# A change to a kernel

A Trainium2 kernel in raw Bass. Each change is traced through the code before it is run; then its result is given, and at the end why.

## The inputs

From the reference program:

~~~python
kernel_name = 'mk_gnn_preln_d4_gnn_r16_4f8170'
~~~

The reference program's inputs, by name, type and shape:

~~~text
x: float32 [625, 512]
src: int32 [20000]
dst: int32 [20000]
edge_attr_4: float32 [20000, 4]
edge_attr_64: float32 [20000, 64]
edge_attr_8: float32 [20000, 8]
edge_type_8: int32 [20000]
edge_weight: float32 [20000]
L0_gnn_W: float32 [512, 1024]
L0_gnn_b: float32 [512]
L1_gnn_basis0: float32 [4, 512, 512]
L1_gnn_comp0: float32 [8, 4]
L1_gnn_bias0: float32 [512]
L1_gnn_loop0: float32 [512, 512]
L1_gnn_basis1: float32 [4, 512, 512]
L1_gnn_comp1: float32 [8, 4]
L1_gnn_bias1: float32 [512]
L1_gnn_loop1: float32 [512, 512]
L2_gnn_W_up0: float32 [128, 128]
L2_gnn_W_up1: float32 [128, 128]
L2_gnn_W_mlp1: float32 [8, 64]
L2_gnn_W_mlp2: float32 [64, 64]
L2_gnn_W_mlp3: float32 [64, 64]
L2_gnn_W_mlp4: float32 [64, 512]
L2_gnn_W_out0: float32 [256, 128]
L2_gnn_W_out1: float32 [256, 128]
L3_gnn_W1: float32 [1088, 512]
L3_gnn_b1: float32 [512]
L3_gnn_W2: float32 [512, 512]
L3_gnn_b2: float32 [512]
L3_gnn_W3: float32 [1024, 512]
L3_gnn_b3: float32 [512]
L3_gnn_W4: float32 [512, 512]
L3_gnn_b4: float32 [512]
L3_gnn_gamma: float32 [512]
L3_gnn_beta: float32 [512]
~~~

## The kernel

This version passes the check below. Parts that the changes do not touch are left out, as marked.

~~~python
import numpy as np
import concourse.bass as bass
from concourse import mybir
from contextlib import ExitStack
FP32 = mybir.dt.float32
BF16 = mybir.dt.bfloat16
FP16 = mybir.dt.float16
I32 = mybir.dt.int32
U32 = mybir.dt.uint32
ALU = mybir.AluOpType
ACT = mybir.ActivationFunctionType
AX = mybir.AxisListType
P = 128
NODES, D, EDGES = 625, 512, 20000
NB, BN = 5, 125
EP = 125
EC = EDGES // EP
TG = 4
SG = TG * P
RING = 4
NG = (EDGES + NB * (SG - 1)) // SG
# ... lines 22 to 24 left out
A64, A8, SMALL, SRC, DST = 0, 64, 72, 77, 78
Y, WEIGHT = 0, 4
RELS, BASES = 8, 4
MUL, HID = 128, 64
CELL = 16
# ... lines 30 to 33 left out
PT = 2 * NI
# ... lines 35 to 37 left out
COEFS = 2 * BASES
# ... lines 39 to 43 left out
    def __init__(self, nc, args, out):
        self.nc, self.inp, self.out = nc, args, out
        self.keep = ExitStack()
    def sb(self, name, shape, dt=FP32, ctx=None):
        return (ctx or self.keep).enter_context(self.nc.sbuf_tensor(name, shape, dt))
def constants(pg):
    nc = pg.nc
    pg.iota_free = pg.sb("iota_free", [P, P])
    pg.iota_src = pg.sb("iota_src", [P, PW], FP16)
    pg.iota_lane = pg.sb("iota_lane", [P, PT], BF16)
    pg.iota16 = pg.sb("iota16", [P, P], BF16)
    pg.lane_no = pg.sb("lane_no", [P, 1])
    pg.ident = pg.sb("ident", [P, P])
    pg.ones = pg.sb("ones", [P, P])
    pg.ident16 = pg.sb("ident16", [P, P], BF16)
    pg.before = pg.sb("before", [P, P])
    pg.ln2 = pg.sb("ln2", [P, 1])
    pg.record = pg.sb("slot_record", [P, NT, 4])
    pg.src_row = pg.sb("src_row", [P, NT], U32)
    pg.dst_in_block = pg.sb("dst_in_block", [P, NT])
    pg.block_of_tile = pg.sb("block_of_tile", [P, NT])
    pg.block_of_group = pg.sb("block_of_group", [1, NG], I32)
    pg.slot_row = pg.sb("slot_row", [EP, EC], U32)
    pg.x = pg.sb("x", [BN, NB, D])
    pg.h_room = pg.sb("h", [P, NB, D])
    pg.h = pg.h_room[0:BN, :, :]
    pg.hT = pg.sb("hT", [P, D // P, NODES])
    pg.sorted = nc.dram_tensor("sorted_records", [NT * P, RECORD], FP32).ap()
    pg.pair_keep, pg.pair_once = ExitStack(), ExitStack()
    pg.pairs = pg.sb("pairs", [P, NB, COEFS + 1, PW], ctx=pg.pair_keep)
    pg.edge_record = pg.sb("edge_record", [P, LANDED, RECORD], ctx=pg.pair_keep)
    pg.pair_src = pg.sb("pair_src", [P, PT], ctx=pg.pair_once)
    pg.pair_cell = pg.sb("pair_cell", [P, PT, CELL], BF16, pg.pair_once)
    pg.pair_high = pg.sb("pair_high", [P, PT, COEFS + 1], BF16, pg.pair_once)
    pg.pair_rest = pg.sb("pair_rest", [P, PT, COEFS], FP16, pg.pair_once)
    pg.pair_lane = pg.sb("pair_lane", [EP, EC], ctx=pg.pair_once)
    pg.pair_tile = pg.sb("pair_tile", [EP, EC], ctx=pg.pair_once)
    pg.key_part = pg.sb("key_part", [EP, 2, EC], ctx=pg.pair_once)
    pg.weight_part = pg.sb("weight_part", [EP, 3, EC], ctx=pg.pair_once)
    pg.late_ends = pg.sb("late_ends", [EP, EC - EARLY, 2], ctx=pg.pair_once)
    pg.column_of_item = pg.sb("column_of_item", [1, NI], I32, pg.pair_once)
    room = pg.pairs[:, :, :, :].rearrange("p s n d -> p (s n d)")
    late, rank, empty = (EC - EARLY) * RECORD, EC * BUCKETS, NT * RECORD // 5
    pg.late_record = room[0:EP, 0:late].rearrange("p (j r) -> p j r", r=RECORD)
    pg.bucket_rank = room[0:EP, late:late + rank].rearrange("p (b j) -> p b j", j=EC)
    pg.blank = room[:, late + rank:late + rank + empty]
    halves = room[0:EP, late + rank + empty:late + rank + empty + rank].bitcast(BF16)
    pg.first_in_row = halves[:, 0:rank].rearrange("p (b j) -> p b j", j=EC)
    pg.bucket_mine = halves[:, rank:2 * rank].rearrange("p (b j) -> p b j", j=EC)
    used = late + rank + empty + rank
    pg.bucket_slot = room[0:EP, used:used + rank].rearrange("p (j b) -> p j b", b=BUCKETS)
    pg.emptied = pg.keep.enter_context(nc.semaphore("emptied"))
    pg.x_in = pg.keep.enter_context(nc.semaphore("x_in"))
    pg.record_in = pg.keep.enter_context(nc.semaphore("late_record_in"))
    pg.scattered = pg.keep.enter_context(nc.semaphore("record_scattered"))
    pg.arrived = [pg.keep.enter_context(nc.semaphore(f"arrived{b}")) for b in range(RING * TG)]
    pg.landed = [0] * (RING * TG)
    with nc.semaphore("filled") as filled, nc.Block() as block:
# ... lines 102 to 123 left out
def place_edges(pg):
    nc = pg.nc
    with ExitStack() as ctx:
        edge_values = pg.h_room[0:EP, :, :].rearrange("p b d -> p (b d)")[:, 0:14 * EC].rearrange("p (n j) -> p n j", j=EC)
        src, rel, dst, block_of, in_block, sub, low, weight, key1, slot, unit = (edge_values[:, n, :] for n in range(11))
# ... lines 129 to 194 left out
        def _(act):
            def fill(to, value):
                parts, size = to.shape
# ... lines 198 to 234 left out
            def link(ins):
                done[0] += 1
                ins.then_inc(sem["chain"], 1)
                dve.wait_ge(sem["chain"], done[0])
# ... lines 239 to 338 left out
def order_pairs(pg):
    nc = pg.nc
    with ExitStack() as ctx:
# ... lines 342 to 346 left out
        room = pg.h_room[:, :, :].rearrange("p b d -> p (b d)")
        masks = room[:, 0:RELS * PT].rearrange("p (r t) -> p r t", t=PT)
        rel, weight = (room[:, (RELS + n) * PT:(RELS + n + 1) * PT] for n in range(2))
        low = room[:, (RELS + 2) * PT:(RELS + 2) * PT + PT // 2].bitcast(BF16)
# ... lines 351 to 354 left out
        pg.minus_src = room_T[:, PT * COEFS:PT * (COEFS + 1)]
        coef = room_T[:, 0:PT * COEFS].rearrange("p (t n) -> p t n", n=COEFS)
        slots_ps = ctx.enter_context(nc.psum_tensor("pair_slots_ps", [P, 3, 512], FP32))
        lanes_hot, keys_hot, weights_hot, free, zeroed, placed, comp_in, chain = (
            ctx.enter_context(nc.semaphore(n)) for n in (
# ... lines 360 to 375 left out
        def _(pe):
            pe.sem_inc(free, 4)
# ... lines 378 to 396 left out
        def _(act):
# ... lines 398 to 407 left out
            pairs = pg.pairs[:, :, :, :].rearrange("p s n d -> p (s n d)")
            size = pairs.shape[1] // 4
# ... lines 410 to 413 left out
        def _(dve):
            done = [0]
            def link(ins):
                done[0] += 1
                ins.then_inc(chain, 1)
                dve.wait_ge(chain, done[0])
# ... lines 420 to 475 left out
def build_pairs(pg):
    nc = pg.nc
    ROUND = 4
    with ExitStack() as ctx:
        src_hot = pg.sb("src_hot", [P, 2, 2, PW], BF16, ctx)
        src_off = pg.sb("src_off", [P, PW], FP16, ctx)
        high = pg.sb("cell_high", [P, 2, 2, COEFS + 1, CELL], BF16, ctx)
        rest = pg.sb("cell_rest", [P, 2, 2, COEFS, CELL], FP16, ctx)
        ps = [ctx.enter_context(nc.psum_tensor(f"pairs_ps{h}", [P, 6, 256], FP32)) for h in range(2)]
        first_hot, off_made, second_hot, cells_made, used, added = (
            ctx.enter_context(nc.semaphore(f"pairs_{n}"))
# ... lines 487 to 495 left out
        def _(pe):
            pe.sem_inc(used, 2)
            with pe.Fori(0, NI // 2) as i:
                for h in range(2):
# ... lines 500 to 502 left out
                    for k in range(2):
# ... lines 504 to 507 left out
                        for sb in range(NB):
# ... lines 509 to 512 left out
                            last = nc.tensor.matmul(ps[h][:, sb, 0:COEFS * CELL], hot,
# ... lines 514 to 517 left out
        def _(pool):
            with pool.Fori(0, NI // 2) as i:
                for h in range(2):
# ... lines 521 to 524 left out
                    for to, of in ((high, pg.pair_high), (rest, pg.pair_rest)):
# ... lines 526 to 531 left out
        def _(act):
            act.sem_inc(second_hot, 1)
            with act.Fori(0, NI // 2) as i:
                for h in range(2):
                    g = 2 * i + h
                    act.wait_ge(second_hot, g + 1)
                    nc.scalar.activation(src_off[:, :], pg.iota_src[:, :], ACT.Abs,
                                         bias=pg.minus_src[:, bass.ds(2 * g + 1, 1)]).then_inc(off_made, 1)
                    act.wait_ge(off_made, g + 1)
                    act.wait_ge(used, g + 1)
                    nc.scalar.activation(src_hot[:, h, 1, :], src_off[:, :], ACT.Relu, bias=pg.ones[:, 0:1],
                                         scale=-1.0).then_inc(second_hot, 1)
            act.wait_ge(pg.record_in, 16)
            for n, column in enumerate((SRC, DST)):
                nc.scalar.copy(pg.edge_record[0:EP, 0:EC - EARLY, column], pg.late_ends[:, :, n])
        @block.vector
        def _(dve):
# ... lines 549 to 552 left out
            def add(g, h):
# ... lines 554 to 557 left out
                into = pg.pairs[:, :, :, bass.ds(at, CELL)]
                nc.vector.tensor_tensor(into, into, ps[h][:, 0:NB, 0:(COEFS + 1) * CELL]
                                        .rearrange("p s (n d) -> p s n d", d=CELL), ALU.add).then_inc(added, 1)
            dve.sem_inc(added, 2)
# ... lines 562 to 565 left out
                    add(ROUND * i + h, h % 2)
            operand(NI - 1, 1)
            add(NI - 2, 0)
            add(NI - 1, 1)
    pg.pair_once.close()
def gather_sems(pg, ctx, tag, ring=2):
    nc = pg.nc
    sems = {n: ctx.enter_context(nc.semaphore(f"{tag}_{n}")) for n in ("idx_copied", "gather_free", "passed")}
    sems["arrived"] = pg.arrived
    sems["before"] = list(pg.landed)
# ... lines 576 to 582 stand in the diff
        mv = pg.sb(f"{tag}_mv", [BN, NB, 2], ctx=ctx)
        sd = pg.sb(f"{tag}_sd", [BN, NB], ctx=ctx)
# ... lines 585 to 593 stand in the diff
            for b in range(NB):
                last = nc.vector.bn_stats(out=stats[:, b, :], in_=pg.x[:, b, :])
            last.then_inc(chain, 1)
            dve.wait_ge(chain, 1)
            for b in range(NB):
                last = nc.vector.bn_aggr(out=mv[:, b, :], in_=stats[:, b, :])
            last.then_inc(chain, 1)
            dve.wait_ge(chain, 2)
            nc.vector.tensor_scalar(sd[:, :], mv[:, :, 1], EPS, None, ALU.add).then_inc(var, 1)
            dve.wait_ge(root, 1)
            nc.vector.reciprocal(rs[:, :], sd[:, :]).then_inc(chain, 1)
# ... lines 605 to 613 stand in the diff
            nc.scalar.sqrt(sd[:, :], sd[:, :]).then_inc(root, 1)
            act.wait_ge(scaled, 1)
# ... lines 616 to 627 stand in the diff
                pe.wait_ge(normed, b + 1)
                if b >= 2:
                    pe.wait_ge(taken, b - 1)
                for f in range(D // P):
                    last = nc.tensor.transpose(ps[b % 2][:, f, 0:BN], pg.h[:, b, f * P:(f + 1) * P],
                                               pg.ident[0:BN, 0:BN])
                last.then_inc(turned, 1)
def transpose_nodes(pg, tag, src, dst, blocks_of_columns):
    nc = pg.nc
    with ExitStack() as ctx:
        ps = [ctx.enter_context(nc.psum_tensor(f"{tag}_ps{i}", [P, 4, P], FP32)) for i in range(2)]
        turned, taken = (ctx.enter_context(nc.semaphore(f"{tag}_{n}")) for n in ("turned", "taken"))
        block = ctx.enter_context(nc.Block())
        steps = [(b, f0) for b in range(NB) for f0 in range(0, blocks_of_columns, 4)]
        @block.tensor
        def _(pe):
            for n, (b, f0) in enumerate(steps):
                if n >= 2:
                    pe.wait_ge(taken, n - 1)
                for f in range(4):
                    last = nc.tensor.transpose(ps[n % 2][:, f, 0:BN], src[:, b, (f0 + f) * P:(f0 + f + 1) * P],
                                               pg.ident[0:BN, 0:BN])
                last.then_inc(turned, 1)
        @block.vector
        def _(dve):
            for n, (b, f0) in enumerate(steps):
                dve.wait_ge(turned, n + 1)
                nc.vector.tensor_copy(dst[:, f0:f0 + 4, b * BN:(b + 1) * BN], ps[n % 2][:, :, 0:BN]).then_inc(taken, 1)
def row_on_all(row, partitions):
    return row.rearrange("(a n) -> a n", a=1).broadcast_to([partitions, row.shape[0]])
def weight_rows(w):
    return w.rearrange("(f p) n -> p f n", p=P)
def node_stage(pg, tag, loads, products, finish, scalar_finish=None):
    nc = pg.nc
    with ExitStack() as ctx:
        ps = [ctx.enter_context(nc.psum_tensor(f"{tag}_ps{i}", [P, D], FP32)) for i in range(2)]
        loaded, made, taken, chain, half, given = (ctx.enter_context(nc.semaphore(f"{tag}_{n}"))
                                                   for n in ("loaded", "made", "taken", "chain", "half", "given"))
        block = ctx.enter_context(nc.Block())
        @block.sync
        def _(sp):
            for to, src in loads:
                sp.dma_start(to, src).then_inc(loaded, 16)
            sp.wait_ge(loaded, 16 * len(loads))
        @block.tensor
        def _(pe):
            pe.wait_ge(loaded, 16 * len(loads))
            for b in range(NB):
                if b >= 2:
                    pe.wait_ge(taken, b - 1)
                products(b, ps[b % 2]).then_inc(made, 1)
        @block.vector
        def _(dve):
            done = [0]
            def link(ins):
                done[0] += 1
                ins.then_inc(chain, 1)
                dve.wait_ge(chain, done[0])
            dve.wait_ge(loaded, 16 * len(loads))
            for b in range(NB):
                dve.wait_ge(made, b + 1)
                finish(b, ps[b % 2][0:BN, :], link).then_inc(taken, 1)
def accumulate(nc, out, pairs):
    for n, (lhsT, rhs) in enumerate(pairs):
        last = nc.tensor.matmul(out, lhsT, rhs, start=(n == 0), stop=(n == len(pairs) - 1))
    return last
def nodes_of(b):
    return slice(b * BN, (b + 1) * BN)
def pair_columns(pg, sb, n, b):
    return pg.pairs[0:BN, sb, n, b * P:(b + 1) * P]
def neighbor_mean(pg, total):
    nc = pg.nc
    with ExitStack() as ctx:
        count = pg.sb("count0", [BN, NB], ctx=ctx)
        share = pg.sb("share0", [BN, NB], ctx=ctx)
        ps = [ctx.enter_context(nc.psum_tensor(f"mean_ps{n}", [P, D], FP32)) for n in range(2)]
        count_ps = ctx.enter_context(nc.psum_tensor("count_ps", [P, D], FP32))
        made, taken, chain = (ctx.enter_context(nc.semaphore(f"mean_{n}")) for n in ("made", "taken", "chain"))
        block = ctx.enter_context(nc.Block())
        @block.tensor
        def _(pe):
            for b in range(NB):
                accumulate(nc, count_ps[:, b:b + 1],
                           [(pair_columns(pg, sb, COEFS, b), pg.ones[0:BN, 0:1]) for sb in range(NB)])\
                    .then_inc(made, 1)
            for b in range(NB):
                if b >= 2:
                    pe.wait_ge(taken, b - 1)
                accumulate(nc, ps[b % 2][:, :], [(pair_columns(pg, sb, COEFS, b), pg.h[:, sb, :])
# ... lines 717 to 722 stand in the diff
            nc.vector.reciprocal(share[:, :], count[:, :]).then_inc(chain, 1)
            dve.wait_ge(chain, 2)
            for b in range(NB):
                dve.wait_ge(made, NB + b + 1)
                nc.vector.tensor_scalar(total[:, b, :], ps[b % 2][0:BN, :], share[:, b:b + 1], None,
                                        ALU.mult).then_inc(taken, 1)
def normalize0(pg):
    normalize(pg, "n0")
def layer0(pg):
    nc = pg.nc
    with ExitStack() as ctx:
        totalT = pg.sb("total0T", [P, 4, NODES], ctx=ctx)
        with ExitStack() as early:
            total = pg.sb("total0", [BN, NB, D], ctx=early)
            neighbor_mean(pg, total)
            transpose_nodes(pg, "t0", total, totalT, 4)
        w = pg.sb("w0", [P, 8, D], ctx=ctx)
        bias = pg.sb("bias0", [BN, D], ctx=ctx)
        def products(b, ps):
            return accumulate(nc, ps[0:BN, :], [(pg.hT[:, f, nodes_of(b)], w[:, f, :]) for f in range(4)]
                              + [(totalT[:, f, nodes_of(b)], w[:, 4 + f, :]) for f in range(4)])
        def finish(b, ps, link):
            link(nc.vector.tensor_tensor(pg.x[:, b, :], pg.x[:, b, :], ps, ALU.add))
# ... lines 746 to 784 stand in the diff
                ctx.enter_context(nc.semaphore(f"attr_{n}")) for n in (
                    "high_made", "low_made", "turned_made", "turned_taken", "stored", "chunk_read", "small_made", "small_taken",
                    "small_stored"))
            landed = [ctx.enter_context(nc.semaphore(f"attr_landed{n}")) for n in range(2)]
        block = ctx.enter_context(nc.Block())
        def chunk(n):
# ... lines 791 to 803 stand in the diff
                    sp.wait_ge(chunk_read, n - 1)
# ... lines 805 to 839 stand in the diff
                pool.wait_ge(pg.record_in, 16)
# ... lines 841 to 858 stand in the diff
                    pe.wait_ge(turned_taken, u)
                for t in range(UT):
# ... lines 861 to 893 stand in the diff
                    if n >= 1:
                        pe.wait_ge(small_taken, n)
                    for s in range(sets.start, sets.stop):
                        last = nc.tensor.transpose(attr_ps[:, s % 4, :], small[:, s, :, :].rearrange("p t a -> p (t a)"),
                                                   pg.ident[:, :])
                    last.then_inc(small_made, 1)
        @block.scalar
        def _(act):
            def take(u):
                act.wait_ge(turned_made, u + 1)
# ... lines 904 to 923 stand in the diff
            done = [0]
            def link(ins):
# ... lines 926 to 945 stand in the diff
                    link(nc.vector.tensor_copy(small[:, :, :, :].rearrange("p s t a -> p (s t) a")[:, at, :],
# ... lines 947 to 972 stand in the diff
        body(g, g, g)
    with eng.Fori(1, NG // RING - 1) as i:
        for r in range(RING):
            body(RING * i + r, r, RING)
    for r in range(RING):
        body(NG - RING + r, r, NG - RING + r)
def message_pass(pg, tag, tableU, total):
    nc = pg.nc
    M = 8 * MUL
    LAST = NG - 1
    HALF = SG // 2
    with ExitStack() as ctx:
# ... lines 985 to 1003 left out
        (zeroed, loaded, parts_made, cleared, hot_ready, scattered, layer_made, layer_done, low_made,
         tp_ready, t2_ready, q_chain, msg_dve, msg_act, added) = (
            ctx.enter_context(nc.semaphore(f"u_{n}")) for n in (
                "zeroed", "loaded", "parts_made", "cleared", "hot_ready", "scattered", "layer_made",
                "layer_done", "low_made", "tp_ready", "t2_ready", "q_chain", "msg_dve", "msg_act", "added"))
        attr_in = [ctx.enter_context(nc.semaphore(f"u_attr_in{h}")) for h in range(2)]
# ... lines 1010 to 1013 left out
        def _(sp):
            sp.sem_inc(layer_made, 6)
            sp.wait_ge(zeroed, 4)
            for to, src in ((w1, "W_mlp1"), (w2, "W_mlp2"), (w3, "W_mlp3")):
                rows = pg.inp[f"L2_gnn_{src}"].shape[0]
                for n in range(2):
                    sp.dma_start(to[n * rows:(n + 1) * rows, n * HID:(n + 1) * HID],
                                 pg.inp[f"L2_gnn_{src}"]).then_inc(loaded, 16)
            for n in range(2):
                sp.dma_start(w4[n * HID:(n + 1) * HID, n, :], pg.inp["L2_gnn_W_mlp4"]).then_inc(loaded, 16)
# ... lines 1024 to 1031 left out
        def _(pool):
            free, arrived, earlier = sems["gather_free"], sems["arrived"], sems["before"]
            idx_copied, passed = sems["idx_copied"], sems["passed"]
            def gather_rows(g, r):
                pool.wait_ge(free, (g + 1) * TG)
                pool.sem_inc(passed, 1)
                nc.gpsimd.tensor_copy(idx[:, r, :], pg.src_row[:, bass.ds(g * TG, TG)]).then_inc(idx_copied, 1)
                pool.wait_ge(idx_copied, g + 1)
                pool.sem_inc(passed, 1)
# ... lines 1041 to 1059 left out
        def _(pe):
# ... lines 1061 to 1067 left out
            def path_weights(g, h, k):
                cols = slice((k % 2) * P, (k % 2 + 1) * P)
                if k == 0:
                    pe.wait_ge(low_made, g + 1)
                high, low = upper(hid3[:, h, cols]), hid3_low[:, h, cols]
# ... lines 1073 to 1126 left out
        def _(dve):
            def hid3_low_part(g, h):
                dve.wait_ge(layer_done, 3 * g + 3)
                nc.vector.tensor_tensor(hid3_low[:, h, :], hid3[:, h, :], upper(hid3[:, h, :]),
                                        ALU.subtract).then_inc(low_made, 1)
# ... lines 1132 to 1137 left out
            def paths(g, r, k, more):
# ... lines 1139 to 1167 left out
                if k == TG - 1:
                    dve.wait_ge(msg_dve, t + 1 + TG)
                    dve.sem_inc(sems["gather_free"], TG)
# ... lines 1171 to 1183 left out
            dve.sem_inc(sems["gather_free"], RING * TG)
            dve.sem_inc(msg_dve, TG)
            dve.sem_inc(scattered, 2 * TG)
# ... lines 1187 to 1200 left out
def layer2(pg):
# ... lines 1202 to 1204 left out
    with ExitStack() as ctx:
        total = pg.sb("total2", [BN, NB, 8 * MUL], ctx=ctx)
        with ExitStack() as up:
# ... lines 1208 to 1226 left out
            with nc.semaphore("up_out") as stored, nc.Block() as block:
# ... lines 1228 to 1246 left out
        def finish(b, ps, link):
            link(nc.vector.scalar_tensor_tensor(out=pg.x[:, b, 0:MUL], in0=ps[:, 0:MUL], scalar=float(scale),
                                                in1=pg.x[:, b, 0:MUL], op0=ALU.mult, op1=ALU.add))
            link(nc.vector.scalar_tensor_tensor(out=pg.x[:, b, 0:MUL], in0=p4_ps[b % 2][0:BN, 0:MUL],
                                                scalar=float(scale / np.sqrt(3.0)), in1=pg.x[:, b, 0:MUL],
                                                op0=ALU.mult, op1=ALU.add))
            xv = pg.x[:, b, MUL:D].rearrange("p (u m) -> p m u", m=3)
            return nc.vector.scalar_tensor_tensor(out=xv, in0=ps[:, MUL:D].rearrange("p (m u) -> p m u", m=3),
                                                  scalar=float(scale), in1=xv, op0=ALU.mult, op1=ALU.add)
# ... lines 1256 to 1259 left out
def dst_rows(pg):
    nc = pg.nc
    pg.dst_row = nc.dram_tensor("dst_row", [NG, SG], BF16).ap()
    with ExitStack() as ctx:
        turned = pg.sb("dst_turned", [P, 2, P], BF16, ctx)
        ps = ctx.enter_context(nc.psum_tensor("dst_ps", [P, 2, P], FP32))
        made, taken, stored = (ctx.enter_context(nc.semaphore(f"dst_{n}")) for n in ("made", "taken", "stored"))
# ... lines 1267 to 1286 left out
def edge_mlp_pass(pg, table_src, by_dst, w_attr, w_attr_rest, w2, bias2, total):
    nc = pg.nc
    UNITS = 2 * NG
    AHEAD = 4
    with ExitStack() as ctx:
# ... lines 1292 to 1298 left out
        first = pg.sb("e_first", [P, 2, 4, SG], ctx=ctx)
# ... lines 1300 to 1308 left out
        (cleared, hot_ready, scattered, hotT_ready, dst_ready, pre_ready, grown1, clamped1, act1_chain, den1_ready,
         mish1_ready, low1, two_ready, two_biased, grown2, clamped2, act2_chain, den2_ready, mish2_ready,
         low2, added) = (
            ctx.enter_context(nc.semaphore(f"e_{n}")) for n in (
# ... lines 1313 to 1337 left out
        def _(pool):
# ... lines 1339 to 1350 left out
            def low_of_first(n, r, u):
                pool.wait_ge(mish1_ready, n + 1 + 2)
                full = first[:, r % 2, 2 * u:2 * u + 2, :]
# ... lines 1354 to 1377 left out
        def _(pe):
            def first_layer(n, g, r, u):
# ... lines 1380 to 1388 left out
                for i in range(2):
                    f = 2 * u + i
                    cols = slice(f * P, (f + 1) * P)
# ... lines 1392 to 1402 left out
            def second_layer(n, g, r, u, i):
# ... lines 1404 to 1407 left out
                pairs = []
                for f in range(4):
                    high, low = upper(first[:, r % 2, f, tile]), first_low[:, r % 2, f, tile]
# ... lines 1411 to 1437 left out
        def _(act):
# ... lines 1439 to 1446 left out
            def square1(n, u):
                act.wait_ge(clamped1, n + 1)
                nc.scalar.activation(act1[:, u, :, :], act1[:, u, :, :], ACT.Square,
                                     bias=pg.ones[:, 0:1]).then_inc(act1_chain, 1)
            def square2(n, u):
                act.wait_ge(clamped2, n + 1)
                nc.scalar.activation(act2[:, u, :, :], act2[:, u, :, :], ACT.Square,
                                     bias=pg.ones[:, 0:1]).then_inc(act2_chain, 1)
            def log1(n, u):
                act.wait_ge(act1_chain, 2 * n + 1)
                nc.scalar.activation(act1[:, u, :, :], act1[:, u, :, :], ACT.Ln,
                                     bias=pg.ones[:, 0:1]).then_inc(act1_chain, 1)
            def log2(n, u):
                act.wait_ge(act2_chain, 2 * n + 1)
                nc.scalar.activation(act2[:, u, :, :], act2[:, u, :, :], ACT.Ln,
                                     bias=pg.ones[:, 0:1]).then_inc(act2_chain, 1)
            def share1(n, u):
                act.wait_ge(act1_chain, 2 * n + 2)
                nc.scalar.activation(act1[:, u, :, :], act1[:, u, :, :], ACT.Exp, scale=-1.0,
                                     bias=pg.ln2[:, 0:1]).then_inc(den1_ready, 1)
            def share2(n, u):
                act.wait_ge(act2_chain, 2 * n + 2)
                nc.scalar.activation(act2[:, u, :, :], act2[:, u, :, :], ACT.Exp, scale=-1.0,
                                     bias=pg.ln2[:, 0:1]).then_inc(den2_ready, 1)
# ... lines 1471 to 1679 left out
        def finish(b, ps, link):
            link(nc.vector.tensor_tensor(e[:, b, :], pg.h[:, b, :], ps, ALU.add))
            return nc.vector.tensor_tensor(e[:, b, :], e[:, b, :], rows["b4"][:, :], ALU.add)
# ... lines 1683 to 1701 left out
                def link(ins):
                    done[0] += 1
                    ins.then_inc(chain, 1)
                    dve.wait_ge(chain, done[0])
# ... lines 1706 to 1729 left out
    pg = Program(nc, args, out)
# ... lines 1731 to 1752 left out
~~~

## The check

Each version is built for the chip and then run in the instruction-level simulator with its race detector on. The run must end, and the outputs must be finite and agree with the reference within bounds. A version can fail by a data race, a semaphore race, a deadlock, NaN or inf, wrong values, a read of memory that it has not written, or a refusal by the build. The simulator fills memory that was never written with NaN and refuses most reads of bytes that still belong to an earlier tile. The race detector takes semaphore waits and drains, with what follows from them, as order. Queue order serves between TensorE's matmuls and transposes, except in the row-tile case below; on another engine it does not order a compute instruction's write after an earlier compute instruction's read, whatever the distance. It also counts as data races, when nothing orders them, two engines on one PSUM bank and 32-partition quadrant, reads included; two matmuls from different row tiles of one tiling mode into one bank and quadrant; and two Pool instructions in which different Q7 cores both read or both write the same 16 partitions, the cores being counted from each operand's start partition. A wait on an engine's compute instruction covers its earlier compute instructions. Most reads of SBUF or PSUM bytes last written under another tensor's name are refused, padding included.

## Change 1, to the kernel above

~~~diff
--- before.py
+++ after.py
@@ -576,7 +576,7 @@
     for b in range(ring * TG):
         pg.landed[b] += 16 * (NG // ring)
     return sems
-def normalize(pg, tag, h_table=None):
+def normalize(pg, tag, h_table=None, room=None):
     nc = pg.nc
     with ExitStack() as ctx:
         stats = pg.sb(f"{tag}_stats", [BN, NB, 6], ctx=ctx)
@@ -585,9 +585,9 @@
         rs = pg.sb(f"{tag}_rs", [BN, NB], ctx=ctx)
         nmr = pg.sb(f"{tag}_nmr", [BN, NB], ctx=ctx)
         ps = [ctx.enter_context(nc.psum_tensor(f"{tag}_ps{i}", [P, D // P, P], FP32)) for i in range(2)]
-        chain, var, root, scaled, normed, turned, taken, stored = (
+        chain, var, root, scaled, normed, turned, high_made, taken, stored = (
             ctx.enter_context(nc.semaphore(f"{tag}_{n}"))
-            for n in ("chain", "var", "root", "scaled", "normed", "turned", "taken", "stored"))
+            for n in ("chain", "var", "root", "scaled", "normed", "turned", "high_made", "taken", "stored"))
         block = ctx.enter_context(nc.Block())
         @block.vector
         def _(dve):
@@ -605,9 +605,16 @@
             dve.wait_ge(chain, 3)
             nc.vector.scalar_tensor_tensor(out=nmr[:, :], in0=mv[:, :, 0], scalar=-1.0, in1=rs[:, :],
                                            op0=ALU.mult, op1=ALU.mult).then_inc(scaled, 1)
-            for b in range(NB):
-                dve.wait_ge(turned, b + 1)
-                nc.vector.tensor_copy(pg.hT[:, :, b * BN:(b + 1) * BN], ps[b % 2][:, :, 0:BN]).then_inc(taken, 1)
+            if room is None:
+                for b in range(NB):
+                    dve.wait_ge(turned, b + 1)
+                    nc.vector.tensor_copy(pg.hT[:, :, nodes_of(b)], ps[b % 2][:, :, 0:BN]).then_inc(taken, 1)
+            else:
+                conv_weight_low(pg, room, dve, 0)
+                for b in range(NB):
+                    dve.wait_ge(high_made, b + 1)
+                    nc.vector.tensor_tensor(hT_parts(pg)[:, 1, :, nodes_of(b)], ps[b % 2][:, :, 0:BN],
+                                            hT_parts(pg)[:, 0, :, nodes_of(b)], ALU.subtract).then_inc(taken, 1)
         @block.scalar
         def _(act):
             act.wait_ge(var, 1)
@@ -616,12 +623,21 @@
             for b in range(NB):
                 nc.scalar.activation(pg.h[:, b, :], pg.x[:, b, :], ACT.Relu, bias=nmr[:, b:b + 1],
                                      scale=rs[:, b:b + 1]).then_inc(normed, 1)
+            if room is not None:
+                conv_weight_high(pg, room, act, 0)
+                for b in range(NB):
+                    act.wait_ge(turned, b + 1)
+                    nc.scalar.copy(hT_parts(pg)[:, 0, :, nodes_of(b)], ps[b % 2][:, :, 0:BN]).then_inc(high_made, 1)
         @block.sync
         def _(sp):
             if h_table is not None:
                 sp.wait_ge(normed, NB)
                 sp.dma_start(h_table.rearrange("(b p) d -> p b d", p=BN), pg.h[:, :, :]).then_inc(stored, 16)
                 sp.wait_ge(stored, 16)
+            if room is not None:
+                load_conv_weight(pg, room, sp, 0)
+                for c in range(CONVS):
+                    sp.dma_start(room.bias[:, c, :], row_on_all(pg.inp[f"L1_gnn_bias{c}"], BN)).then_inc(room.bias_in, 16)
         @block.tensor
         def _(pe):
             for b in range(NB):
@@ -717,6 +733,8 @@
                                                  for sb in range(NB)]).then_inc(made, 1)
         @block.vector
         def _(dve):
+            for n in range(BASES):
+                split_pairs(pg, n)
             dve.wait_ge(made, NB)
             nc.vector.tensor_scalar(count[:, :], count_ps[0:BN, 0:NB], 1.0, None, ALU.max).then_inc(chain, 1)
             dve.wait_ge(chain, 1)
@@ -746,39 +764,72 @@
             return nc.vector.tensor_tensor(pg.x[:, b, :], pg.x[:, b, :], bias[:, :], ALU.add)
         node_stage(pg, "w0s", [(w[:, :, :], weight_rows(pg.inp["L0_gnn_W"])),
                                (bias[:, :], row_on_all(pg.inp["L0_gnn_b"], BN))], products, finish)
-def relation_conv(pg, c):
+CONVS = 2
+UT = 2 * TG
+class ConvRoom:
+    def __init__(self, pg, ctx):
+        nc = pg.nc
+        self.full = pg.sb("conv_w", [P, 4, D], ctx=ctx)
+        self.parts = pg.sb("conv_w_parts", [P, 2, 2, 4, D], BF16, ctx)
+        self.spare = pg.pairs[:, :, COEFS, :]
+        self.mixed = self.spare[:, :, 0:D].bitcast(BF16).rearrange("p n (a d) -> p n a d", a=2)
+        self.bias = pg.sb("conv_bias", [BN, CONVS, D], ctx=ctx)
+        self.w_in, self.w_high, self.w_split, self.w_read, self.bias_in = (
+            ctx.enter_context(nc.semaphore(f"conv_{n}")) for n in ("w_in", "w_high", "w_split", "w_read", "bias_in"))
+def load_conv_weight(pg, room, sp, m):
+    c, k = divmod(m, BASES + 1)
+    src = pg.inp[f"L1_gnn_loop{c}"] if k == 0 else pg.inp[f"L1_gnn_basis{c}"][k - 1, :, :]
+    if m >= 1:
+        sp.wait_ge(room.w_split, m)
+    sp.dma_start(room.full[:, :, :], weight_rows(src)).then_inc(room.w_in, 16)
+def conv_weight_high(pg, room, act, m):
+    act.wait_ge(room.w_in, 16 * (m + 1))
+    if m >= 2:
+        act.wait_ge(room.w_read, m - 1)
+    pg.nc.scalar.copy(room.parts[:, m % 2, 0, :, :], room.full[:, :, :]).then_inc(room.w_high, 1)
+def conv_weight_low(pg, room, dve, m):
+    dve.wait_ge(room.w_high, m + 1)
+    pg.nc.vector.tensor_tensor(room.parts[:, m % 2, 1, :, :], room.full[:, :, :], room.parts[:, m % 2, 0, :, :],
+                               ALU.subtract).then_inc(room.w_split, 1)
+def three_products(high_a, low_a, high_b, low_b):
+    return [(high_a, high_b), (high_a, low_b), (low_a, high_b)]
+def pair_high(pg, n):
+    return pg.pairs[0:BN, :, n, :].bitcast(BF16)[..., 1::2]
+def pair_low(pg, n):
+    return pg.pairs[0:BN, :, n, :].bitcast(BF16)[..., 0::2]
+def split_pairs(pg, n):
+    return pg.nc.vector.tensor_tensor(pair_low(pg, n), pg.pairs[0:BN, :, n, :], pair_high(pg, n), ALU.subtract)
+def hT_parts(pg):
+    return pg.hT[:, :, :].rearrange("p f n -> p (f n)").bitcast(BF16).rearrange("p (a f n) -> p a f n", a=2, f=4)
+def relation_conv(pg, c, room):
     nc = pg.nc
-    UT = 2 * TG
     UNITS = NT // UT
     STEPS = BASES * NB
     CU = LANDED // (2 * UT)
     CHUNKS = (UNITS + CU - 1) // CU
     SETS = NT // 16
+    FIRST = c * (BASES + 1)
     with ExitStack() as ctx:
-        w = pg.sb(f"rc{c}_w", [P, 2, 4, D], ctx=ctx)
-        bias = pg.sb(f"rc{c}_bias", [BN, D], ctx=ctx)
-        mix_room = pg.sb(f"rc{c}_mixed", [P, NB, D], ctx=ctx)
-        mixed = mix_room[0:BN, :, :]
+        mixed, bias, hT = room.mixed, room.bias[:, c, :], hT_parts(pg)
         out_ps = [ctx.enter_context(nc.psum_tensor(f"rc{c}_out{b}", [P, D], FP32)) for b in range(NB)]
         mix_ps = [ctx.enter_context(nc.psum_tensor(f"rc{c}_mix{n}", [P, D], FP32)) for n in range(2)]
-        bias_in, w_read, mix_made, mix_taken, mix_read, out_made, chain = (
+        mix_made, mix_high, mix_taken, mix_read, out_made, chain, h_made, turned_h, h_high, h_taken = (
             ctx.enter_context(nc.semaphore(f"rc{c}_{n}")) for n in
-            ("bias_in", "w_read", "mix_made", "mix_taken", "mix_read", "out_made", "chain"))
-        w_in = [ctx.enter_context(nc.semaphore(f"rc{c}_w_in{n}")) for n in range(2)]
+            ("mix_made", "mix_high", "mix_taken", "mix_read", "out_made", "chain", "h_made", "turned_h", "h_high",
+             "h_taken"))
         if c == 1:
             pg.attr_parts = nc.dram_tensor("attr_parts", [NG, P, SG], BF16).ap()
             pg.attr8T = nc.dram_tensor("attr8T", [NT, SMALL - A8, P], FP32).ap()
             landing = pg.edge_record
             place = pg.sb("place", [P, NT], ctx=ctx)
             filled = pg.sb("filled_slot", [P, NT], ctx=ctx)
-            room = pg.h_room[:, :, :].rearrange("p b d -> p (b d)")
+            h_room = pg.h_room[:, :, :].rearrange("p b d -> p (b d)")
             size = NT * (SMALL - A8)
-            small = room[:, 0:size].rearrange("p (s t a) -> p s t a", s=SETS, t=16)
-            halves = room[:, size:size + UT * P].bitcast(BF16)
+            small = h_room[:, 0:size].rearrange("p (s t a) -> p s t a", s=SETS, t=16)
+            halves = h_room[:, size:size + UT * P].bitcast(BF16)
             parts = halves[:, 0:UT * P].rearrange("p (t n a) -> p t n a", t=UT, n=2)
             turned = halves[:, UT * P:2 * UT * P]
-            small_turned = mix_room[:, :, :].rearrange("p b d -> p (b d)")[:, 0:SETS * P]\
-                .rearrange("p (s e) -> p s e", e=P)
+            small_turned = room.spare[:, :, 0:D].rearrange("p n (s e) -> p n s e", e=P)
             attr_ps = ctx.enter_context(nc.psum_tensor("attr_ps", [P, 4, P], FP32))
             halves_ps = attr_ps[:, :, :].rearrange("p f e -> p (f e)").bitcast(BF16)
             high_made, low_made, turned_made, turned_taken, stored, chunk_read, small_made, small_taken, small_stored = (
@@ -791,13 +842,11 @@
             return slice(n * CU * UT, min((n + 1) * CU, UNITS) * UT)
         def rounds():
             return [slice(4 * n, min(4 * n + 4, SETS)) for n in range((SETS + 3) // 4)]
+        def units_of(n):
+            after = lambda i: i + (i > NB) + (i > 2 * NB)
+            return range(after(n), after(n + 1))
         @block.sync
         def _(sp):
-            def load(k):
-                src = pg.inp[f"L1_gnn_loop{c}"] if k == 0 else pg.inp[f"L1_gnn_basis{c}"][k - 1, :, :]
-                if k >= 2:
-                    sp.wait_ge(w_read, k - 1)
-                sp.dma_start(w[:, k % 2, :, :], weight_rows(src)).then_inc(w_in[k % 2], 16)
             def land(n):
                 rows = pg.sorted.rearrange("(t p) r -> p t r", p=P)
                 if n >= 2:
@@ -805,35 +854,28 @@
                 at = n % 2 * CU * UT
                 sp.dma_start(landing[:, at:at + chunk(n).stop - chunk(n).start, :], rows[:, chunk(n), :])\
                     .then_inc(landed[n % 2], 16)
-            load(0)
-            load(1)
-            sp.dma_start(bias[:, :], row_on_all(pg.inp[f"L1_gnn_bias{c}"], BN)).then_inc(bias_in, 16)
-            if c == 1:
+            if c == 0:
+                for m in range(1, BASES + 2):
+                    load_conv_weight(pg, room, sp, m)
+            else:
+                load_conv_weight(pg, room, sp, FIRST + 1)
                 sp.wait_ge(pg.scattered, 16 * EC)
                 land(0)
                 land(1)
-            load(2)
-            load(3)
-            if c == 1:
                 for u in range(UNITS):
                     sp.wait_ge(turned_taken, u + 1)
                     sp.dma_start(pg.attr_parts[2 * u:2 * u + 2, :, :].rearrange("g r e -> r g e"),
                                  turned[:, :].rearrange("p (g e) -> p g e", g=2)).then_inc(stored, 16)
-                    if u == NB - 1:
-                        load(4)
                     if u % CU == CU - 1 and u // CU + 2 < CHUNKS:
                         land(u // CU + 2)
+                    if u in (0, NB, 2 * NB):
+                        load_conv_weight(pg, room, sp, FIRST + 2 + u // NB)
                 for n, sets in enumerate(rounds()):
                     sp.wait_ge(small_taken, n + 1)
                     sp.dma_start(pg.attr8T.rearrange("(s t) a e -> (t a) s e", t=16)[:, sets, :],
-                                 small_turned[:, sets, :]).then_inc(small_stored, 16)
+                                 small_turned[:, n, 0:sets.stop - sets.start, :]).then_inc(small_stored, 16)
                 sp.wait_ge(stored, 16 * UNITS)
                 sp.wait_ge(small_stored, 16 * len(rounds()))
-            else:
-                load(4)
-            sp.wait_ge(bias_in, 16)
-            for n in range(2):
-                sp.wait_ge(w_in[n], 16 * ((BASES + 2 - n) // 2))
         @block.gpsimd
         def _(pool):
             if c == 0:
@@ -841,18 +883,20 @@
                 scatter_records(pg, range(EARLY, EC))
         @block.tensor
         def _(pe):
+            def weight_products(m, nodes):
+                w = room.parts[:, m % 2, :, :, :]
+                return [pair for f in range(4) for pair in three_products(hT[:, 0, f, nodes], hT[:, 1, f, nodes],
+                                                                          w[:, 0, f, :], w[:, 1, f, :])]
             def mix(k, sb):
                 n = k * NB + sb
                 if sb == 0:
-                    pe.wait_ge(w_in[(k + 1) % 2], 16 * ((k + 1) // 2 + 1))
+                    pe.wait_ge(room.w_split, FIRST + k + 2)
                 if n >= 2:
                     pe.wait_ge(mix_taken, n - 1)
-                last = accumulate(nc, mix_ps[n % 2][0:BN, :], [(pg.hT[:, f, nodes_of(sb)], w[:, (k + 1) % 2, f, :])
-                                                               for f in range(4)])
-                last.then_inc(mix_made, 1)
+                accumulate(nc, mix_ps[n % 2][0:BN, :], weight_products(FIRST + k + 1, nodes_of(sb))).then_inc(mix_made, 1)
                 if sb == NB - 1:
                     pe.wait_ge(mix_made, n + 1)
-                    pe.sem_inc(w_read, 1)
+                    pe.sem_inc(room.w_read, 1)
             def turn(u):
                 pe.wait_ge(low_made, u + 1)
                 if u >= 1:
@@ -861,33 +905,43 @@
                     last = nc.tensor.transpose(halves_ps[:, t * P:(t + 1) * P],
                                                parts[:, t, :, :].rearrange("p n a -> p (n a)"), pg.ident16[:, :])
                 last.then_inc(turned_made, 1)
-            pe.wait_ge(w_in[0], 16)
+            pe.wait_ge(room.w_split, FIRST + 1)
             for b in range(NB):
-                for f in range(4):
-                    last = nc.tensor.matmul(out_ps[b][0:BN, :], pg.hT[:, f, nodes_of(b)], w[:, 0, f, :],
-                                            start=(f == 0), stop=False)
-            last.then_inc(w_read, 1)
+                for i, (lhsT, rhs) in enumerate(weight_products(FIRST, nodes_of(b))):
+                    last = nc.tensor.matmul(out_ps[b][0:BN, :], lhsT, rhs, start=(i == 0), stop=False)
+            last.then_inc(room.w_read, 1)
             for sb in range(NB):
                 mix(0, sb)
             for k in range(BASES):
+                high, low = pair_high(pg, c * BASES + k), pair_low(pg, c * BASES + k)
                 for sb in range(NB):
                     pe.wait_ge(mix_taken, k * NB + sb + 1)
+                    end = k == BASES - 1 and sb == NB - 1
                     for b in range(NB):
-                        last = nc.tensor.matmul(out_ps[b][0:BN, :],
-                                                pg.pairs[0:BN, sb, c * BASES + k, b * P:b * P + BN],
-                                                mixed[:, sb, :], start=False,
-                                                stop=(k == BASES - 1 and sb == NB - 1))
-                        if k == BASES - 1 and sb == NB - 1:
+                        cols = slice(b * P, b * P + BN)
+                        trio = three_products(high[:, sb, cols], low[:, sb, cols], mixed[0:BN, sb, 0, :],
+                                              mixed[0:BN, sb, 1, :])
+                        for i, (lhsT, rhs) in enumerate(trio):
+                            last = nc.tensor.matmul(out_ps[b][0:BN, :], lhsT, rhs, start=False, stop=(end and i == 2))
+                        if end:
                             last.then_inc(out_made, 1)
                     if k < BASES - 1:
                         last.then_inc(mix_read, 1)
                     if c == 1:
-                        turn(k * NB + sb)
+                        for u in units_of(k * NB + sb):
+                            turn(u)
                     if k < BASES - 1:
                         mix(k + 1, sb)
-            if c == 1:
-                for u in range(STEPS, UNITS):
-                    turn(u)
+            if c == 0:
+                for b in range(NB):
+                    pe.wait_ge(h_made, b + 1)
+                    if b >= 2:
+                        pe.wait_ge(h_taken, b - 1)
+                    for f in range(4):
+                        last = nc.tensor.transpose(mix_ps[b % 2][:, f * P:f * P + BN], pg.h[:, b, f * P:(f + 1) * P],
+                                                   pg.ident[0:BN, 0:BN])
+                    last.then_inc(turned_h, 1)
+            else:
                 pe.wait_ge(turned_taken, UNITS)
                 pe.wait_ge(chunk_read, CHUNKS)
                 for n, sets in enumerate(rounds()):
@@ -904,20 +958,30 @@
                 if u >= 1:
                     act.wait_ge(stored, 16 * u)
                 nc.scalar.copy(turned[:, :], halves_ps[:, :]).then_inc(turned_taken, 1)
+            conv_weight_high(pg, room, act, FIRST + 1)
             for n in range(STEPS):
                 if c == 1 and n >= NB:
-                    take(n - NB)
+                    for u in units_of(n - NB):
+                        take(u)
                 act.wait_ge(mix_made, n + 1)
                 if n >= NB:
                     act.wait_ge(mix_read, n - NB + 1)
-                nc.scalar.copy(mixed[:, n % NB, :], mix_ps[n % 2][0:BN, :]).then_inc(mix_taken, 1)
-            if c == 1:
-                for u in range(STEPS - NB, UNITS):
-                    take(u)
-                act.wait_ge(out_made, NB)
+                nc.scalar.copy(mixed[0:BN, n % NB, 0, :], mix_ps[n % 2][0:BN, :]).then_inc(mix_high, 1)
+                if n % NB == 2 and FIRST + n // NB + 2 < CONVS * (BASES + 1):
+                    conv_weight_high(pg, room, act, FIRST + n // NB + 2)
+            if c == 0:
+                for b in range(NB):
+                    act.wait_ge(turned_h, b + 1)
+                    nc.scalar.copy(hT[:, 0, :, nodes_of(b)],
+                                   mix_ps[b % 2][:, :].rearrange("p (f n) -> p f n", f=4)[:, :, 0:BN])\
+                        .then_inc(h_high, 1)
+            else:
+                for n in range(STEPS - NB, STEPS):
+                    for u in units_of(n):
+                        take(u)
                 for n, sets in enumerate(rounds()):
                     act.wait_ge(small_made, n + 1)
-                    nc.scalar.copy(small_turned[:, sets, :], attr_ps[:, 0:sets.stop - sets.start, :])\
+                    nc.scalar.copy(small_turned[:, n, 0:sets.stop - sets.start, :], attr_ps[:, 0:sets.stop - sets.start, :])\
                         .then_inc(small_taken, 1)
         @block.vector
         def _(dve):
@@ -926,20 +990,25 @@
                 done[0] += 1
                 ins.then_inc(chain, 1)
                 dve.wait_ge(chain, done[0])
-            if c == 1:
-                for n in range(CHUNKS):
-                    at = chunk(n)
-                    first = n % 2 * CU * UT
-                    tiles = landing[:, first:first + at.stop - at.start, :]
+            def mixed_low(n):
+                dve.wait_ge(mix_high, n + 1)
+                nc.vector.tensor_tensor(mixed[0:BN, n % NB, 1, :], mix_ps[n % 2][0:BN, :], mixed[0:BN, n % NB, 0, :],
+                                        ALU.subtract).then_inc(mix_taken, 1)
+                if n % NB == 2 and FIRST + n // NB + 2 < CONVS * (BASES + 1):
+                    conv_weight_low(pg, room, dve, FIRST + n // NB + 2)
+            def unit(u):
+                n = u // CU
+                at, first = chunk(n), n % 2 * CU * UT
+                tiles = landing[:, first:first + at.stop - at.start, :]
+                if u % CU == 0:
                     dve.wait_ge(landed[n % 2], 16 * (n // 2 + 1))
-                    for u in range(at.start // UT, at.stop // UT):
-                        if u >= 1:
-                            dve.wait_ge(turned_made, u)
-                        x = tiles[:, (u - n * CU) * UT:(u - n * CU + 1) * UT, 0:A8]
-                        nc.vector.tensor_copy(parts[:, :, 0, :], x).then_inc(high_made, 1)
-                        dve.wait_ge(high_made, u + 1)
-                        nc.vector.tensor_tensor(parts[:, :, 1, :], x, parts[:, :, 0, :],
-                                                ALU.subtract).then_inc(low_made, 1)
+                if u >= 1:
+                    dve.wait_ge(turned_made, u)
+                x = tiles[:, (u - n * CU) * UT:(u - n * CU + 1) * UT, 0:A8]
+                nc.vector.tensor_copy(parts[:, :, 0, :], x).then_inc(high_made, 1)
+                dve.wait_ge(high_made, u + 1)
+                nc.vector.tensor_tensor(parts[:, :, 1, :], x, parts[:, :, 0, :], ALU.subtract).then_inc(low_made, 1)
+                if (u + 1) * UT == at.stop:
                     nc.vector.tensor_copy(pg.record[:, at, :], tiles[:, :, SMALL:SMALL + 4])
                     nc.vector.tensor_copy(pg.src_row[:, at], tiles[:, :, SRC])
                     nc.vector.tensor_copy(place[:, at], tiles[:, :, DST])
@@ -947,26 +1016,49 @@
                                                tiles[:, :, A8:SMALL]))
                     dve.wait_ge(low_made, at.stop // UT)
                     dve.sem_inc(chunk_read, 1)
+            conv_weight_low(pg, room, dve, FIRST + 1)
+            for n in range(NB):
+                mixed_low(n)
+            for n in range(STEPS):
+                if c == 0 and n % NB == 0:
+                    split_pairs(pg, BASES + n // NB)
+                if c == 1:
+                    for u in units_of(n):
+                        unit(u)
+                if n + NB < STEPS:
+                    mixed_low(n + NB)
+            if c == 1:
                 link(nc.vector.tensor_scalar(filled[:, :], place[:, :], 0.0, None, ALU.is_gt))
                 link(nc.vector.scalar_tensor_tensor(out=place[:, :], in0=pg.block_of_tile[:, :], scalar=-float(BN),
                                                     in1=place[:, :], op0=ALU.mult, op1=ALU.add))
                 link(nc.vector.tensor_tensor(place[:, :], place[:, :], filled[:, :], ALU.mult))
                 nc.vector.tensor_scalar(pg.dst_in_block[:, :], place[:, :], -1.0, None, ALU.add)
-            dve.wait_ge(bias_in, 16)
-            for b in range(NB):
+            dve.wait_ge(room.bias_in, 16 * CONVS)
+            def finish(b):
                 dve.wait_ge(out_made, b + 1)
                 if c == 0:
-                    link(nc.vector.tensor_tensor(pg.h[:, b, :], out_ps[b][0:BN, :], bias[:, :], ALU.add))
-                    nc.vector.tensor_scalar(pg.h[:, b, :], pg.h[:, b, :], 0.0, None, ALU.max)
+                    link(nc.vector.tensor_tensor(pg.h[:, b, :], out_ps[b][0:BN, :], bias, ALU.add))
+                    nc.vector.tensor_scalar(pg.h[:, b, :], pg.h[:, b, :], 0.0, None, ALU.max).then_inc(h_made, 1)
                 else:
                     link(nc.vector.tensor_tensor(pg.x[:, b, :], pg.x[:, b, :], out_ps[b][0:BN, :], ALU.add))
-                    nc.vector.tensor_tensor(pg.x[:, b, :], pg.x[:, b, :], bias[:, :], ALU.add)
+                    nc.vector.tensor_tensor(pg.x[:, b, :], pg.x[:, b, :], bias, ALU.add)
+            def transposed_low(b):
+                dve.wait_ge(h_high, b + 1)
+                nc.vector.tensor_tensor(hT[:, 1, :, nodes_of(b)],
+                                        mix_ps[b % 2][:, :].rearrange("p (f n) -> p f n", f=4)[:, :, 0:BN],
+                                        hT[:, 0, :, nodes_of(b)], ALU.subtract).then_inc(h_taken, 1)
+            for b in range(NB):
+                finish(b)
+                if c == 0 and b >= 1:
+                    transposed_low(b - 1)
+            if c == 0:
+                transposed_low(NB - 1)
 def layer1(pg):
-    normalize(pg, "n1")
-    for c in range(2):
-        relation_conv(pg, c)
-        if c == 0:
-            transpose_nodes(pg, "t1", pg.h, pg.hT, 4)
+    with ExitStack() as ctx:
+        room = ConvRoom(pg, ctx)
+        normalize(pg, "n1", room=room)
+        for c in range(CONVS):
+            relation_conv(pg, c, room)
     pg.pair_keep.close()
 def four_at_a_time(eng, body):
     for g in range(RING):
~~~

### Trace

1. The diff, in order.
   - `normalize` gains `room` and semaphore `high_made`. With a room, ACT writes the high bf16 half of `hT` and DVE the low half, from `ps[b % 2]`. Weight 0 and two bias rows are loaded there.
   - `neighbor_mean`: DVE runs `split_pairs` for n = 0..3, in place in `pg.pairs`.
   - `ConvRoom`: `full`, `parts`, `bias`, five semaphores, and `mixed` laid over the count column `pairs[:, :, COEFS, :]`.
   - `relation_conv`: weights m = 0..9 stream through `full`; all products become three bf16 products; `small_turned` moves onto `spare`; `units_of` spreads the turning of attributes over the steps; `act.wait_ge(out_made, NB)` and the `bias_in`/`w_in` waits at the end of SP go.
   - Conv 0 ends by transposing `h` into `hT` itself; `transpose_nodes` goes from `layer1`.

2. Sizes. NG = (20000 + 5·511)//512 = 44. With four tiles a group NT = 176, so UNITS = 22, SETS = 11, rounds = 3, STEPS = 20. `after(5)` = 5 and `after(6)` = 7, `after(10)` = 11 and `after(11)` = 13, `after(20)` = 22: `units_of` over 0..19 gives 0..21 once each. The three rounds fit the five rows of `spare`. SBUF: old 16384 + 2048 + 10240 = 28672 bytes; new 8192 + 16384 + 4096 = 28672. PSUM in conv 1: 5 + 2 + 1 = 8 banks.

3. Does the in-place `split_pairs` destroy a value still needed? Its output is the low half of the same word as its input, element by element, with a step of 2. The Trainium skill's VectorE page puts the packed mode on 16-bit data with step ±1, so each word is read before its own half is replaced. `neighbor_mean` reads only column COEFS = 8, and columns 0..7 are split before their conv: 0..3 in the earlier block, 4..7 in conv 0 by `split_pairs(pg, BASES + n // NB)`. Harmless.

4. Banks in `normalize`. Could ACT and DVE meet on one bank? DVE waits `high_made` b + 1. ACT's next use of that bank is b + 2, which needs `turned` b + 3, and PE first waits `taken` b + 1, incremented by DVE's subtraction of b. `pe.wait_ge(taken, b - 1)` closes it.

5. Conv 0, FIRST = 0. Loads counted in `w_in`: m = 0 in `normalize`, then `range(1, BASES + 2)` gives 1..5. Load 1 waits `w_split` 1, which `normalize` supplied. ACT's prologue does high(1), DVE's low(1), so `w_split` = 2 and load 2 goes. At n = 2 ACT runs high(2): `w_in` 48 and `w_read` 1, both reachable, since PE's loop-weight products need only `w_split` 1. n = 7 gives m = 3 with `w_read` 2, after `mix(0, 4)`; n = 12 gives 4; n = 17 gives 5 with `w_read` 4, after `mix(2, 4)`. SP in this conv waits for nothing but `w_split`, so every trip moves. At the end: `w_in` = 96, `w_split` = 6, `w_read` = 5.

6. Conv 0's tail. PE transposes into `mix_ps` after it has waited `mix_taken` 20, so the mix readers are done. `h_made` b + 1 follows the relu; `h_taken` b − 1 is met because `transposed_low(b - 1)` comes right after `finish(b)`, which depends only on `out_made`. The new `hT` halves are written after `turned_h`, which PE reaches after every read of the old ones.

7. Conv 1, FIRST = 5. SP begins with `load_conv_weight(pg, room, sp, FIRST + 1)`: m = 6, waiting `w_split` 6, already met; `w_in` rises to 112. ACT's high(6) waits 16·7 = 112 and `w_read` 5: met. DVE's low(6) makes `w_split` 7.

8. Who loads m = 7, and when? The only later load in this conv is
   `if u in (0, NB, 2 * NB): load_conv_weight(pg, room, sp, FIRST + 2 + u // NB)`,
   giving m = 7 at u = 0. It stands inside the u loop, below `sp.wait_ge(turned_taken, u + 1)`. So load 7 needs `turned_taken` ≥ 1.

9. Who increments `turned_taken`? `take(u)` on ACT: `nc.scalar.copy(turned[:, :], halves_ps[:, :]).then_inc(turned_taken, 1)`. ACT calls it under `if c == 1 and n >= NB`, so `take(0)` comes at n = 5. PE's `if u >= 1` with a wait of `u` agrees with a count that starts at zero.

10. What does ACT do before n = 5? At n = 2 it copies `mixed` and then meets
    `if n % NB == 2 and FIRST + n // NB + 2 < CONVS * (BASES + 1)`: 5 + 0 + 2 = 7 < 10, so `conv_weight_high(pg, room, act, 7)`. Its first line is `act.wait_ge(room.w_in, 16 * (m + 1))`, 128. Loads issued by then are 0..6, which is 112. The missing 16 belong to load 7.

11. Could anything else break the circle? ACT takes its stream in order, so n = 3 to 5 stay behind the wait. DVE reaches `mixed_low(2)`, then `conv_weight_low(7)`, and waits `w_high` 8 from ACT. PE has `mix_taken` 3 and `mix_made` up to 5 at most: `mix(0, 4)` needs `mix_taken` 3, and output step sb = 3 needs 4, which never comes. PE may reach `turn(0)`, which waits `low_made` 1, but `unit(0)` lies after DVE's prologue, so that also stays shut. SP sits at `turned_taken` ≥ 1. Pool has no part in conv 1 here. The circle is ACT (load 7) → SP (`turned_taken`) → ACT (`take(0)` at n = 5), and no timing alters it.

12. Is it only the first trip? For m = 8 the load is at u = 5 while ACT wants it at n = 7, having taken only units 0 and 1 by then (n = 5, 6); n = 7 takes unit 2. That trip would be short as well, so the pairing of load and use is late throughout conv 1.

13. The removed `act.wait_ge(out_made, NB)`: `small_turned` now lies over `mixed`, read by PE's last products. ACT's copy waits `small_made`, set by a transpose issued after those matmuls, and the TensorE page says matmuls start and complete in program order. That removal does no damage.

14. Bias: two DMAs share `bias_in`, but DVE waits the full total, `16 * CONVS`, before use. Nothing is read on a partial count.

15. Weighing. Races and reads traced close on their lines; the alignment, space and bank counts hold. The one fault, steps 8 to 11, holds on every schedule: conv 1 should stop at ACT's n = 2 wait for weight 7, with SP, DVE and PE behind it. The forecast is a deadlock.

Verdict before the run: it deadlocks (chance of passing: 3 in 100).

### Result

The version deadlocked.

~~~text
DeadlockException: Deadlock detected!
simulate(): machine quiescent with 33 timeline(s) still parked — deadlock:
  core 0 I-2902: parked on SemWait { wait: SyncWait { sync_type: semaphore, id: 208, ant_name: Some("attr_turned_taken"), wait_mode: sem_ge_imm, wait_value: Some(1), wait_reg: None }, receive_overhead_ns: 0 }
  core 0 I-3113: parked on SemWait { wait: SyncWait { sync_type: semaphore, id: 206, ant_name: Some("attr_low_made"), wait_mode: sem_ge_imm, wait_value: Some(1), wait_reg: None }, receive_overhead_ns: 29 }
  core 0 I-3866: parked on SemWait { wait: SyncWait { sync_type: semaphore, id: 171, ant_name: Some("conv_w_in"), wait_mode: sem_ge_imm, wait_value: Some(128), wait_reg: None }, receive_overhead_ns: 4 }
  core 0 I-4005: parked on SemWait { wait: SyncWait { sync_type: semaphore, id: 172, ant_name: Some("conv_w_high"), wait_mode: sem_ge_imm, wait_value: Some(8), wait_reg: None }, receive_overhead_ns: 7 }
[cut]
~~~

## Trying a fix

Steps 8 to 12 found this. I-3866 is ACT's wait for "conv_w_in" 128, load 7; I-2902 is SP at "attr_turned_taken" 1, before that load. I-3113 and I-4005 are PE and DVE behind. Every later load sits one trip too late.

~~~diff
--- before.py
+++ after.py
@@ -863,4 +863,5 @@
                 land(0)
                 land(1)
+                load_conv_weight(pg, room, sp, FIRST + 2)
                 for u in range(UNITS):
                     sp.wait_ge(turned_taken, u + 1)
@@ -869,6 +870,6 @@
                     if u % CU == CU - 1 and u // CU + 2 < CHUNKS:
                         land(u // CU + 2)
-                    if u in (0, NB, 2 * NB):
-                        load_conv_weight(pg, room, sp, FIRST + 2 + u // NB)
+                    if u in (0, NB):
+                        load_conv_weight(pg, room, sp, FIRST + 3 + u // NB)
                 for n, sets in enumerate(rounds()):
                     sp.wait_ge(small_taken, n + 1)
~~~

Load 7 now needs only w_split 7 from the prologue. Load 8 follows take(0) and w_split 8, before ACT's n = 7; load 9 follows take(5) and w_split 9, before n = 12. Each load still waits for the last readers of full, and w_in ends at 160. SP could stall at a landing, but its chunk_read wait is fed by units already made. The remaining risk is a fault in conv 1 that the early stop hid. Chance of passing: 85 in 100.

The patched version passed the check.

The run confirms that conv 1 completes with the loads reordered; neither hunk ran alone, and the patched version was not run on a chip. The patch cures the fault and gives up no part of the change. "Load 7 now needs only w_split 7" is too narrow: in SP's stream it also follows `sp.wait_ge(pg.scattered, 16 * EC)`. The forecast's view of landings takes `CU` from `LANDED`, which is set in left-out lines.

## Why change 1 failed

The rule comes from the code: a load must not wait for work that its consumer's engine issues only after needing that load.

Before the change, SP issued loads 0 to 3 above the unit loop and `load(4)` at u = NB - 1. ACT waited for no weight itself; PE did, and it first needed load 4 at `mix(3, 0)`, after `turn(10)`. So `take(4)`, which that load waited for, did not stand behind it. Loads 0 to 3 waited for no `take(u)`. These are program waits, so a chip would hang too (not run).

The trace in hindsight. Steps 8 to 10 decided it.

Step 11 hedges "PE may reach `turn(0)`" and speaks of sb = 3. PE does stop in `turn(0)` at k = 0, sb = 0, after `mix(0, 4)`, so it never comes to the output step of sb = 3.

Step 6 says `finish(b)` "depends only on `out_made`". It also waits its own `chain` through `link`, and `bias_in` is waited before it; no harm follows.

Step 12's later shortfall recounts correctly: load 8 stood behind unit 5, with units 0 to 2 taken. Step 2 takes NT from left-out lines. The failing run stopped in conv 1, so it does not test what step 13 says about `small_turned`; the patched version keeps those lines and passed with the race detector on.

To carry over. When a prefetch is moved into a loop paced by another engine's semaphore, list for each load the count its issue waits for and the count the consumer has reached when it first needs that load. Begin with the first trip.
